# A change to a kernel

A Trainium2 kernel in Tile. Each change is traced through the code before it is run; then its result is given, and at the end why.

## The kernel

This version passes the check below. Parts that the changes do not touch are left out, as marked.

~~~python
import math
from contextlib import ExitStack
import concourse.bass as bass
import concourse.tile as tile
from concourse import mybir
from concourse._compat import with_exitstack
from concourse.masks import make_identity
FP = mybir.dt.float32
AF = mybir.ActivationFunctionType
ALU = mybir.AluOpType
AX = mybir.AxisListType
PSUM = bass.MemoryType.PSUM
P = 128
D = 512
NC = D // P
XH, XHD = 16, 32
IMG = 257
CHUNK = 512
# ... lines 19 to 21 left out
GH = 2
NG = SH // GH
GW = GH * SHD
# ... lines 25 to 30 left out
def general_block(ctx: ExitStack, tc: tile.TileContext, a: dict, out: bass.AP):
# ... lines 32 to 34 left out
    small = ctx.enter_context(tc.tile_pool(name="small", bufs=3))
    aw = ctx.enter_context(tc.tile_pool(name="aw", bufs=2))
    ps_a = ctx.enter_context(tc.tile_pool(name="ps_a", bufs=3, space=PSUM))
    ps_o = ctx.enter_context(tc.tile_pool(name="ps_o", bufs=1, space=PSUM))
    def bank(name, shape=(P, 512)):
        return ps_a.tile(list(shape), FP, tag="a", name=name)
# ... lines 41 to 48 left out
    def inv_sqrt(dst, src):
        m, n = src.shape
        nc.gpsimd.tensor_tensor(dst, src, neghalf[:m, :n], op=ALU.pow)
# ... lines 52 to 68 left out
        for nm in "qkv":
# ... lines 70 to 80 left out
    with ExitStack() as xs:
        ps_s = xs.enter_context(tc.tile_pool(name="ps_x", bufs=1, space=PSUM))
        wp = xs.enter_context(tc.tile_pool(name="xw", bufs=4))
        xc = xs.enter_context(tc.tile_pool(name="xc", bufs=1))
        rowp = xs.enter_context(tc.tile_pool(name="rowp", bufs=2))
        blk = xs.enter_context(tc.tile_pool(name="blk", bufs=2))
        krp = xs.enter_context(tc.tile_pool(name="krp", bufs=3))
        wide = xs.enter_context(tc.tile_pool(name="wide", bufs=3))
        vp_ = xs.enter_context(tc.tile_pool(name="vp_", bufs=5))
        spill = xs.enter_context(tc.tile_pool(name="spill", bufs=1, space=bass.MemoryType.DRAM))
        def load_w(nm):
            t = wp.tile([P, NC, D], FP, tag="w", name=f"w_{nm}")
            nc.sync.dma_start(out=t, in_=a[nm])
            return t
# ... lines 95 to 107 left out
        blocks, tiles = [], []
        m = -(-IMG // 3)
        blocks.append(("img", 0, IMG, [(o, min(m, IMG - o)) for o in range(0, IMG, m)]))
        for l0 in range(IMG, n_ctx, CHUNK):
            n = min(CHUNK, n_ctx - l0)
            blocks.append(("txt", l0, n, [(o, min(P, n - o)) for o in range(0, n, P)]))
        for b, (part, _, _, ts) in enumerate(blocks):
            for j, (o, m) in enumerate(ts):
                tiles.append((b, part, o, m))
        NB, NT = len(blocks), len(tiles)
        firsts = {"img": 0, "txt": len(blocks[0][3])}
        lasts = {"img": firsts["txt"] - 1, "txt": NT - 1}
        widest = {"img": blocks[0][3][0][1], "txt": P}
        tile0 = [0]
        for blk_ in blocks:
            tile0.append(tile0[-1] + len(blk_[3]))
        def row_groups(ts):
            got = []
# ... lines 126 to 131 left out
        ctx_sb, kraw, kdram = {}, {}, {}
        def load_ctx(b, again=""):
            _, l0, n, _ = blocks[b]
            t = blk.tile([P, NC, CHUNK], FP, tag="ctx", name=f"ctx{again}_{b}")
            nc.sync.dma_start(
                out=t[:, :, :n],
                in_=a["ctxT"][:, l0 : l0 + n].rearrange("(c p) l -> p c l", p=P),
            )
            ctx_sb[b] = t
        kw, vw, kb, vb = {}, {}, {}, {}
        qw = load_w("q_w")
# ... lines 143 to 163 left out
        nc.scalar.activation(qsq, q, AF.Square, accum_out=qss)
# ... lines 165 to 168 left out
        qn = xc.tile([P, D], FP, tag="qn", name="qn")
        nc.vector.scalar_tensor_tensor(qn, q, qr, nqw, ALU.mult, ALU.mult)
        qT = {}
        for part in ("img", "txt"):
# ... lines 173 to 179 left out
        sq = {}
        rinv = xc.tile([P, NT], FP, tag="rinv", name="rinv")
        def keys(b, o):
            part, _, n, _ = blocks[b]
            if o == 0:
                kraw[b] = krp.tile([P, NC, CHUNK], FP, tag="kraw", name=f"kraw_{b}")
                sq[b] = wide.tile([P, NC, CHUNK], FP, tag="wide", name=f"sq_{b}")
            kp = bank(f"kp_{b}_{o}")
            for c in range(NC):
                nc.tensor.matmul(
                    kp[:, :n],
                    lhsT=kw[part][:, c, o * P : (o + 1) * P],
                    rhs=ctx_sb[b][:, c, :n],
                    start=(c == 0),
                    stop=(c == NC - 1),
                )
            bias = kb[part][:, o : o + 1]
            nc.scalar.activation(kraw[b][:, o, :n], kp[:, :n], AF.Identity, bias=bias)
            nc.scalar.activation(sq[b][:, o, :n], kp[:, :n], AF.Square, bias=bias)
            if o == NC - 1:
                for w in (2, 1):
                    nc.gpsimd.tensor_tensor(
                        sq[b][:, :w, :n], sq[b][:, :w, :n], sq[b][:, w : 2 * w, :n], op=ALU.add
                    )
                kdram[b] = spill.tile([P, NC, n], FP, tag=f"kd_{b}", name=f"kd_{b}")
                nc.sync.dma_start(out=kdram[b], in_=kraw[b][:, :, :n])
        def key_norms(b):
            ts = blocks[b][3]
            sp = bank(f"ssq_{b}")
            for j, (o, m) in enumerate(ts):
                nc.tensor.matmul(
                    sp[:m, j : j + 1],
                    lhsT=sq[b][:, 0, o : o + m],
                    rhs=ones[:, 0:1],
                    start=True,
                    stop=True,
                )
            ms = small.tile([P, 4], FP, tag="ms", name=f"ms_{b}")
            for j0, j1, m in row_groups(ts):
                nc.vector.tensor_scalar(
                    ms[:m, j0:j1], sp[:m, j0:j1], 1.0 / D, 1e-6, ALU.mult, ALU.add
                )
                inv_sqrt(rinv[:m, tile0[b] + j0 : tile0[b] + j1], ms[:m, j0:j1])
        def scores(t, which):
            b, part, o, m = tiles[t]
            s = ps_s.tile([P, 4, CHUNK], FP, tag="s", name=f"s{which}_{t}")
            for g in range(NC):
                for i in range(4):
                    rows = slice(i * XHD, (i + 1) * XHD)
                    nc.tensor.matmul(
                        s[:m, i, g * P : (g + 1) * P],
                        lhsT=kraw[b][rows, g, o : o + m],
                        rhs=qT[part][rows, g, :],
                        start=True,
                        stop=True,
                    )
            return s
        mx, m_bc = {}, {}
        def largest(t):
            b, part, o, m = tiles[t]
            s = scores(t, "a")
            if t == firsts[part]:
                mx[part] = xc.tile([P, 4, CHUNK], FP, tag=f"mx_{part}", name=f"mx_{part}")
                nc.vector.tensor_scalar(mx[part][:m], s[:m], rinv[:m, t : t + 1], None, ALU.mult)
            else:
                nc.vector.scalar_tensor_tensor(
                    mx[part][:m], s[:m], rinv[:m, t : t + 1], mx[part][:m], ALU.mult, ALU.max
                )
        def query_max(part):
# ... lines 249 to 255 left out
            qm = small.tile([P, XH], FP, tag="qm", name=f"qm_{part}")
            nc.vector.tensor_reduce(qm, tp[:, :, :w], AX.X, ALU.max)
            dg = wide.tile([P, XH, P], FP, tag="wide", name=f"dg_{part}")
# ... lines 259 to 264 left out
            bp = ps_s.tile([P, 4, CHUNK], FP, tag="s", name=f"mb_{part}")
# ... lines 266 to 273 left out
            m_bc[part] = xc.tile([P, 4, CHUNK], FP, tag=f"mb_{part}", name=f"mb_{part}")
            nc.scalar.copy(m_bc[part], bp)
        vv = {}
        def values(t):
            b, part, o, m = tiles[t]
            vv[t] = vp_.tile([P, D], FP, tag="v", name=f"v_{t}")
            vp = bank(f"vp_{t}")
            for c in range(NC):
                nc.tensor.matmul(
                    vp[:m, :],
                    lhsT=ctx_sb[b][:, c, o : o + m],
                    rhs=vw[part][:, c, :],
                    start=(c == 0),
                    stop=(c == NC - 1),
                )
            nc.scalar.copy(vv[t][:m, :], vp[:m, :])
        LAG = 6
        slots = [(b, o) for b in range(NB) for o in range(NC)]
# ... lines 292 to 321 left out
        def load_keys(b):
            n = blocks[b][2]
            kraw[b] = krp.tile([P, NC, CHUNK], FP, tag="kraw", name=f"kback_{b}")
            nc.sync.dma_start(out=kraw[b][:, :, :n], in_=kdram[b])
        lsum, avp = {}, {}
        def weights(t):
            b, part, o, m = tiles[t]
            s = scores(t, "b")
            p = wide.tile([P, 4, CHUNK], FP, tag="wide", name=f"p_{t}")
            nc.vector.scalar_tensor_tensor(
                p[:m], s[:m], rinv[:m, t : t + 1], m_bc[part][:m], ALU.mult, ALU.subtract
            )
            nc.scalar.activation(p[:m], p[:m], AF.Exp)
            if t == firsts[part]:
                lsum[part] = xc.tile([P, 4, CHUNK], FP, tag=f"mx_{part}", name=f"l_{part}")
                nc.gpsimd.tensor_copy(lsum[part][:m], p[:m])
            else:
                nc.gpsimd.tensor_tensor(lsum[part][:m], lsum[part][:m], p[:m], op=ALU.add)
            return p
        def weigh(t, p):
            b, part, o, m = tiles[t]
            if t == firsts[part]:
                avp[part] = ps_o.tile([P, NC, P], FP, tag="o", name=f"av_{part}")
            for g in range(NC):
                for i in range(4):
                    hd = 4 * g + i
                    nc.tensor.matmul(
                        avp[part][i * XHD : (i + 1) * XHD, g, :],
                        lhsT=vv[t][:m, hd * XHD : (hd + 1) * XHD],
                        rhs=p[:m, i, g * P : (g + 1) * P],
                        start=(t == firsts[part] and g == 0),
                        stop=(t == lasts[part] and g == NC - 1),
                        skip_group_check=True,
                    )
        attT = {}
        def finish(part):
            w = widest[part]
            lp = bank(f"lsum_{part}")
# ... lines 360 to 382 left out
        ow = load_w("o_w")
# ... lines 384 to 404 left out
        nc.vector.tensor_tensor(att, attT["txt"], attT["img"], ALU.add)
# ... lines 406 to 410 left out
    ps_s = ctx.enter_context(tc.tile_pool(name="ps_s", bufs=2, space=PSUM))
# ... lines 412 to 442 left out
    for nm in ("shared_gate", "shared_up", "shared_down"):
# ... lines 444 to 455 left out
    def project(g):
        w = groups.pop(g)
        for nm in "qkv":
# ... lines 459 to 461 left out
        got = []
        for nm in "qk":
# ... lines 464 to 474 left out
            for k in range(GH):
                hd = g * GH + k
# ... lines 477 to 485 left out
        vp = bank(f"svp_{g}", (P, GW))
        for c in range(NC):
            nc.tensor.matmul(
                vp, lhsT=hT2[:, c, :], rhs=w["v"][0][:, c, :], start=(c == 0), stop=(c == NC - 1)
# ... lines 490 to 492 left out
        return (*got, v)
    def attend(g, qt, kt, v):
# ... lines 495 to 497 left out
        nm = small.tile([P, GH], FP, tag="snm", name=f"snm_{g}")
        nc.vector.tensor_reduce(nm, s, AX.X, ALU.max, negate=True)
        p = sa2.tile([P, GH, P], FP, tag="sp", name=f"sp_{g}")
        l = small.tile([P, GH], FP, tag="sl", name=f"sl_{g}")
        for k in range(GH):
            nc.scalar.activation(
                p[:, k, :], s[:, k, :], AF.Exp, bias=nm[:, k : k + 1], accum_out=l[:, k : k + 1]
            )
        rl = small.tile([P, GH], FP, tag="srl", name=f"srl_{g}")
        nc.vector.reciprocal(rl, l)
        tp = bank(f"spt_{g}", (P, GH, P))
# ... lines 509 to 511 left out
        nc.scalar.copy(pt, tp)
        o = bank(f"so_{g}", (P, GH, SHD))
# ... lines 514 to 518 left out
        for k in range(GH):
            hd = g * GH + k
            nc.vector.tensor_scalar(
                ao[:, :, hd * nb : (hd + 1) * nb, :].rearrange("s j b i -> s b j i"),
# ... lines 523 to 528 left out
    for g in range(NG):
        got = project(g)
# ... lines 531 to 540 left out
        if pending is not None:
            attend(*pending)
        pending = (g, *got)
# ... lines 544 to 561 left out
    before = sa.tile([P, E, E], FP, tag="before", name="before")
# ... lines 563 to 572 left out
    def top(t, n, k, name):
# ... lines 574 to 581 left out
        rank = small.tile([P, n], FP, tag=f"rank{n}", name=f"rank_{name}")
        nc.vector.tensor_reduce(rank, gt, AX.X, ALU.add)
        sel = small.tile([P, n], FP, tag=f"sel{n}", name=f"sel_{name}")
        nc.vector.tensor_scalar(sel, rank, float(k), None, ALU.is_lt)
        return sel
    lp = bank("gate_ps")
    for c in range(NC):
        nc.tensor.matmul(
            lp[:, :E], lhsT=hT3[:, c, :], rhs=gw[:, c, :], start=(c == 0), stop=(c == NC - 1)
        )
    prob = sa.tile([P, E], FP, tag="prob", name="prob")
    nc.scalar.activation(prob, lp[:, :E], AF.Sigmoid)
# ... lines 594 to 611 left out
    wsum = small.tile([P, 1], FP, tag="wsum", name="wsum")
    nc.vector.tensor_reduce(wsum, gate, AX.X, ALU.add)
    nc.vector.tensor_scalar(wsum, wsum, 1e-20, None, ALU.add)
    winv = small.tile([P, 1], FP, tag="winv", name="winv")
# ... lines 616 to 618 left out
    sp = ps_s.tile([P, 2, D], FP, tag="s", name="shared_ps")
    for k, nm in enumerate(("shared_gate", "shared_up")):
        for c in range(NC):
            nc.tensor.matmul(
                sp[:, k, :], lhsT=hT3[:, c, :], rhs=shared[nm][:, c, :], start=(c == 0), stop=(c == NC - 1)
            )
    ssig = sa.tile([P, D], FP, tag="ssig", name="ssig")
    nc.scalar.activation(ssig, sp[:, 0, :], AF.Sigmoid)
    nc.vector.tensor_tensor(ssig, ssig, sp[:, 0, :], ALU.mult)
    nc.vector.tensor_tensor(ssig, ssig, sp[:, 1, :], ALU.mult)
    sT = sa.tile([P, NC, P], FP, tag="sT", name="sT")
    def expert_up(e):
        w13, _ = experts[e]
# ... lines 632 to 642 left out
    def expert_down(e, hg):
        _, w2 = experts.pop(e)
        tp = bank(f"hgt_{e}", (P, 2, P))
# ... lines 646 to 648 left out
        nc.scalar.copy(ht, tp)
# ... lines 650 to 665 left out
    expert_down(*pending)
    res = sa.tile([P, D], FP, tag="res", name="res")
    nc.vector.tensor_tensor(res, acc, x2, ALU.add)
    nc.sync.dma_start(out=out, in_=res)
@with_exitstack
def fast_block(ctx: ExitStack, tc: tile.TileContext, a: dict, out: bass.AP, amiss: bass.AP):
    nc = tc.nc
# ... lines 673 to 679 stand in the diff
        return ps_a.tile(list(shape), FP, tag="a", name=name)
    x0 = const.tile([P, D], FP, tag="x0", name="x0")
    nc.sync.dma_start(out=x0, in_=a["x"])
    ident = const.tile([P, P], FP, tag="ident", name="ident")
    make_identity(nc, ident)
    ones = const.tile([P, P], FP, tag="ones", name="ones")
    nc.gpsimd.memset(ones, 1.0)
    neghalf = const.tile([P, 4], FP, tag="neghalf", name="neghalf")
    nc.gpsimd.memset(neghalf, -0.5)
    def inv_sqrt(dst, src):
        m, n = src.shape
        nc.gpsimd.tensor_tensor(dst, src, neghalf[:m, :n], op=ALU.pow)
    def layernorm(dst, src, name):
        st = small.tile([P, 6], FP, tag="ln_st", name=f"st_{name}")
        nc.vector.bn_stats(st, src)
        mv = small.tile([P, 2], FP, tag="ln_mv", name=f"mv_{name}")
        nc.vector.bn_aggr(mv, st)
        ve = small.tile([P, 1], FP, tag="ln_ve", name=f"ve_{name}")
        nc.vector.tensor_scalar(ve, mv[:, 1:2], 1e-5, None, ALU.add)
        rs = small.tile([P, 1], FP, tag="ln_rs", name=f"rs_{name}")
        inv_sqrt(rs, ve)
        return nc.vector.tensor_scalar(dst, src, mv[:, 0:1], rs, ALU.subtract, ALU.mult)
    def transpose4(dst, src, name):
        t = bank(f"tp_{name}", (P, NC, P))
        for c in range(NC):
            nc.tensor.transpose(t[:, c, :], src[:, c * P : (c + 1) * P], ident)
        nc.vector.tensor_copy(dst, t)
    def load_group(g):
        w = {}
        for nm in "qkv":
            t = aw.tile([P, 4, GW], FP, tag=f"w{nm}", name=f"w{nm}_{g}")
            nc.sync.dma_start(out=t, in_=a[f"w{nm}_codes"][g])
            s = aw.tile([P, GW], FP, tag=f"s{nm}", name=f"s{nm}_{g}")
# ... lines 713 to 715 left out
            )
            w[nm] = (t, s)
        return w
    groups = {}
    x1 = const.tile([P, D], FP, tag="x1", name="x1")
    x0ob = const.tile([P, D], FP, tag="x0ob", name="x0ob")
# ... lines 722 to 737 stand in the diff
            t = xc.tile([P, NC], FP, tag=f"col_{nm}", name=f"col_{nm}")
            src = a[nm]
            if len(src.shape) == 1:
                with nc.allow_non_contiguous_dma(reason="a column per chunk of 128 channels"):
                    nc.sync.dma_start(out=t, in_=src.rearrange("(c p) -> p c", p=P))
            else:
                nc.sync.dma_start(out=t, in_=src)
            return t
        blocks, tiles = [], []
        m = -(-IMG // 3)
        blocks.append(("img", 0, IMG, [(o, min(m, IMG - o)) for o in range(0, IMG, m)]))
        for l0 in range(IMG, n_ctx, CHUNK):
            n = min(CHUNK, n_ctx - l0)
            blocks.append(("txt", l0, n, [(o, min(P, n - o)) for o in range(0, n, P)]))
        for b, (part, _, _, ts) in enumerate(blocks):
            for o, m in ts:
                tiles.append((b, part, o, m))
        NB, NT = len(blocks), len(tiles)
        firsts = {"img": 0, "txt": len(blocks[0][3])}
        lasts = {"img": firsts["txt"] - 1, "txt": NT - 1}
        widest = {"img": blocks[0][3][0][1], "txt": P}
        tile0 = [0]
        for blk_ in blocks:
            tile0.append(tile0[-1] + len(blk_[3]))
        def row_groups(ts):
            got = []
            for j, (_, m) in enumerate(ts):
                if got and got[-1][2] == m:
                    got[-1][1] = j + 1
                else:
# ... lines 768 to 826 stand in the diff
                    lhsT=sq[b][:, 0, o : o + m],
                    rhs=ones[:, 0:1],
# ... lines 829 to 840 stand in the diff
            s = ps_s.tile([P, 4, CHUNK], FP, tag="s", name=f"s{which}_{t}")
            for g in range(NC):
                for i in range(4):
                    rows = slice(i * XHD, (i + 1) * XHD)
                    nc.tensor.matmul(
                        s[:m, i, g * P : (g + 1) * P],
                        lhsT=kraw[b][rows, g, o : o + m],
                        rhs=qT[part][rows, g, :],
                        start=True,
                        stop=True,
                    )
            return s
        mx, m_bc, qm = {}, {}, {}
        def largest(t, s):
# ... lines 855 to 861 stand in the diff
            else:
                nc.vector.scalar_tensor_tensor(
                    mx[part][:m], s[:m], rinv[:m, t : t + 1], mx[part][:m], ALU.mult, ALU.max
                )
        def query_max(part, name):
            w = widest[part]
            tp = ps_s.tile([P, XH, P], FP, tag="s", name=f"mt_{name}")
            flat = mx[part].rearrange("p i c -> p (i c)")
            for hd in range(XH):
                nc.tensor.transpose(
                    tp[:, hd, :w], flat[:w, hd * P : (hd + 1) * P], ident[:w, :w]
                )
# ... lines 874 to 882 stand in the diff
                bp = bank(f"mbp_{name}_{i}")
                nc.tensor.matmul(
                    bp,
                    lhsT=ones,
                    rhs=dg[:, 4 * i : 4 * i + 4, :].rearrange("p h q -> p (h q)"),
# ... lines 888 to 921 stand in the diff
            nc.scalar.activation(p[:m], p[:m], AF.Exp)
            return p, s
        def weigh(t, p, first, last):
            b, part, o, m = tiles[t]
            for g in range(NC):
                for i in range(4):
# ... lines 928 to 934 stand in the diff
                        skip_group_check=True,
                    )
        def add_up(lp, p, m, first, last):
            for i in range(4):
                nc.tensor.matmul(
                    lp[i * XHD : (i + 1) * XHD, :],
                    lhsT=ones[:m, :XHD],
                    rhs=p[:m, i, :],
                    start=first,
                    stop=last,
# ... lines 945 to 951 stand in the diff
        transpose4(hT, h, "hx")
        qp = bank("q_ps")
        for c in range(NC):
            nc.tensor.matmul(qp, lhsT=hT[:, c, :], rhs=qw[:, c, :], start=(c == 0), stop=(c == NC - 1))
        q = rowp.tile([P, D], FP, tag="h", name="q")
        nc.vector.tensor_tensor(q, qp, qb, ALU.add)
        qsq = rowp.tile([P, D], FP, tag="h", name="qsq")
        qss = small.tile([P, 1], FP, tag="qss", name="qss")
        nc.scalar.activation(qsq, q, AF.Square, accum_out=qss)
        qms = small.tile([P, 1], FP, tag="qms", name="qms")
# ... lines 962 to 970 stand in the diff
                qk, qn, 1.0 / math.sqrt(XHD), nk[part], ALU.mult, ALU.mult
# ... lines 972 to 1013 stand in the diff
        nc.vector.tensor_tensor(
            att_img.rearrange("p g q -> p (g q)"),
            avp["img"].rearrange("p g q -> p (g q)"),
            rl,
            ALU.mult,
        )
        vbs = small.tile([P, NC], FP, tag="vbs", name="vbs")
        nc.gpsimd.tensor_tensor(vbs, vb["img"], vb["txt"], op=ALU.add)
# ... lines 1022 to 1035 stand in the diff
        UP_TO_DATE = (2, 6)
        lsum = xc.tile([P, 4, CHUNK], FP, tag="ls", name="ls")
        def into_sums(t, p, first):
            m = tiles[t][3]
            if first:
                nc.gpsimd.tensor_copy(lsum[:m], p[:m])
            else:
                nc.gpsimd.tensor_tensor(lsum[:m], lsum[:m], p[:m], op=ALU.add)
        def open_epoch(name):
            avp["txt"] = ps_o.tile([P, NC, P], FP, tag="o", name=f"av_{name}")
            if "av" in kept:
                nc.tensor.matmul(
                    avp["txt"].rearrange("p g q -> p (g q)"),
                    lhsT=ident,
                    rhs=kept["av"],
                    start=True,
                    stop=False,
                    skip_group_check=True,
                )
        def add_kept(lp):
            if "l" in kept:
                nc.tensor.matmul(
                    lp, lhsT=ident, rhs=kept["l"], start=True, stop=False, skip_group_check=True
# ... lines 1059 to 1083 stand in the diff
                pend = None
# ... lines 1085 to 1114 stand in the diff
                groups[1] = load_group(1)
        k, p = pend
        lpt = bank("lpt")
        first = add_kept(lpt)
        add_up(lpt, lsum, P, first, False)
        add_up(lpt, p, tiles[k][3], False, True)
        weigh(k, p, False, True)
        rl = rowp.tile([P, D], FP, tag="h", name="rl_txt")
        att = xc.tile([P, NC, P], FP, tag="hT", name="attT")
        op = bank("o_ps")
        for c in range(NC):
            cs = slice(c * P, (c + 1) * P)
            nc.vector.reciprocal(rl[:, cs], lpt[:, cs])
            nc.vector.tensor_tensor(att[:, c, :], avp["txt"][:, c, :], rl[:, cs], ALU.mult)
            nc.vector.tensor_tensor(att[:, c, :], att[:, c, :], att_img[:, c, :], ALU.add)
            nc.tensor.matmul(op, lhsT=att[:, c, :], rhs=ow[:, c, :], start=(c == 0), stop=(c == NC - 1))
        nc.vector.tensor_tensor(x1, op, x0ob, ALU.add)
        q_new = query_max("txt", "end")
        ex = small.tile([P, XH], FP, tag="ex", name="ex_end")
        nc.vector.tensor_tensor(ex, q_new, qm["txt"], ALU.subtract)
        nc.vector.tensor_tensor(over, over, ex, ALU.max)
    ps_s = ctx.enter_context(tc.tile_pool(name="ps_s", bufs=2, space=PSUM))
    sa = ctx.enter_context(tc.tile_pool(name="sa", bufs=1))
    sa2 = ctx.enter_context(tc.tile_pool(name="sa2", bufs=2))
    ew = ctx.enter_context(tc.tile_pool(name="ew", bufs=WBUFS))
    ffp = ctx.enter_context(tc.tile_pool(name="ffp", bufs=2))
# ... lines 1141 to 1167 left out
    for nm in ("shared_gate", "shared_up", "shared_down"):
# ... lines 1169 to 1180 left out
    def project(g):
        w = groups.pop(g)
        for nm in "qkv":
# ... lines 1184 to 1186 left out
        got = []
        for nm in "qk":
            pp = bank(f"{nm}p_{g}", (P, GH, P))
# ... lines 1190 to 1199 left out
            for k in range(GH):
                hd = g * GH + k
                if nm == "q":
                    nc.vector.tensor_scalar(
                        t[:, k, :], pp[:, k, :], bq[:, hd : hd + 1], qscale, ALU.add, ALU.mult
                    )
                else:
                    nc.scalar.activation(
                        t[:, k, :], pp[:, k, :], AF.Identity, bias=bk[:, hd : hd + 1]
                    )
            got.append(t)
        vp = bank(f"svp_{g}", (P, GW))
        for c in range(NC):
            nc.tensor.matmul(
                vp, lhsT=hT2[:, c, :], rhs=w["v"][0][:, c, :], start=(c == 0), stop=(c == NC - 1)
            )
        v = sa2.tile([P, GW], FP, tag="sv", name=f"sv_{g}")
        nc.vector.tensor_tensor(v, vp, bv[:, g * GW : (g + 1) * GW], ALU.add)
        return (*got, v)
    def attend(g, qt, kt, v):
# ... lines 1220 to 1222 left out
        nm = small.tile([P, GH], FP, tag="snm", name=f"snm_{g}")
        nc.vector.tensor_reduce(nm, s, AX.X, ALU.max, negate=True)
        p = sa2.tile([P, GH, P], FP, tag="sp", name=f"sp_{g}")
        l = small.tile([P, GH], FP, tag="sl", name=f"sl_{g}")
        for k in range(GH):
            nc.scalar.activation(
                p[:, k, :], s[:, k, :], AF.Exp, bias=nm[:, k : k + 1], accum_out=l[:, k : k + 1]
            )
        rl = small.tile([P, GH], FP, tag="srl", name=f"srl_{g}")
        nc.vector.reciprocal(rl, l)
        tp = bank(f"spt_{g}", (P, GH, P))
# ... lines 1234 to 1236 left out
        nc.scalar.copy(pt, tp)
        o = bank(f"so_{g}", (P, GH, SHD))
# ... lines 1239 to 1243 left out
        for k in range(GH):
            hd = g * GH + k
            nc.vector.tensor_scalar(
                ao[:, :, hd * nb : (hd + 1) * nb, :].rearrange("s j b i -> s b j i"),
# ... lines 1248 to 1253 left out
    for g in range(NG):
        got = project(g)
# ... lines 1256 to 1265 left out
        if pending is not None:
            attend(*pending)
        pending = (g, *got)
# ... lines 1269 to 1282 left out
    top_over = small.tile([P, 1], FP, tag="top_over", name="top_over")
    nc.vector.tensor_reduce(top_over, over, AX.X, ALU.max)
    far = small.tile([P, 1], FP, tag="far", name="far")
    nc.vector.tensor_scalar(far, top_over, FAR, None, ALU.is_gt)
    n_far = bank("n_far")
# ... lines 1288 to 1293 left out
    before = sa.tile([P, E, E], FP, tag="before", name="before")
# ... lines 1295 to 1318 left out
    lp = bank("gate_ps")
# ... lines 1320 to 1350 left out
    sp = ps_s.tile([P, 2, D], FP, tag="s", name="shared_ps")
    for k, nm in enumerate(("shared_gate", "shared_up")):
# ... lines 1353 to 1361 left out
    def expert_up(e):
        w13, _ = experts[e]
# ... lines 1364 to 1374 left out
    def expert_down(e, hg):
        _, w2 = experts.pop(e)
# ... lines 1377 to 1401 left out
def tile_block(tc: tile.TileContext, a: dict, out: bass.AP):
    nc = tc.nc
    with tc.tile_pool(name="guard", bufs=1) as gp:
# ... lines 1405 to 1421 left out
    for nm in ("q_w", "k_w", "v_w", "k_img_w", "v_img_w", "o_w"):
        a[nm] = _rows(i[x_ + nm].T)
    for nm in ("q_b", "v_b", "v_img_b", "o_b", "norm_q_w", "norm_k_w", "norm_k_img_w"):
        a[nm] = i[x_ + nm]
    for nm in ("k_b", "k_img_b"):
        a[nm] = i[x_ + nm].reshape(NC, P).T
    for nm in "qkv":
# ... lines 1429 to 1433 left out
    for nm in ("bq", "bk"):
        a[nm] = i[s_ + nm].reshape(SH, SHD).T
    for nm in ("bv", "bo"):
# ... lines 1437 to 1443 left out
    for nm in ("shared_gate", "shared_up", "shared_down"):
# ... lines 1445 to 1463 left out
~~~

## The check

Each version is built for the chip and then run in the instruction-level simulator with its race detector on. The run must end, and the outputs must be finite and agree with the reference within bounds. A version can fail by a data race, a semaphore race, a deadlock, NaN or inf, wrong values, a read of memory that it has not written, or a refusal by the build. The simulator fills memory that was never written with NaN and refuses most reads of bytes that still belong to an earlier tile. Tile gives a tile its slot at its first write; tiles of one tag take their slots in the order in which the code first writes them, while other ready work may be reordered; a deadlock over slots is found when the kernel is built.

## Change 1, to the kernel above

~~~diff
--- before.py
+++ after.py
@@ -673,7 +673,6 @@
     n_ctx = a["ctxT"].shape[1]
     const = ctx.enter_context(tc.tile_pool(name="const", bufs=1))
     small = ctx.enter_context(tc.tile_pool(name="small", bufs=3))
-    aw = ctx.enter_context(tc.tile_pool(name="aw", bufs=2))
     ps_a = ctx.enter_context(tc.tile_pool(name="ps_a", bufs=3, space=PSUM))
     ps_o = ctx.enter_context(tc.tile_pool(name="ps_o", bufs=1, space=PSUM))
     def bank(name, shape=(P, 512)):
@@ -722,16 +721,14 @@
     over = const.tile([P, XH], FP, tag="over", name="over")
     with ExitStack() as xs:
         ps_s = xs.enter_context(tc.tile_pool(name="ps_x", bufs=1, space=PSUM))
-        wp = xs.enter_context(tc.tile_pool(name="xw", bufs=4))
         xc = xs.enter_context(tc.tile_pool(name="xc", bufs=1))
         rowp = xs.enter_context(tc.tile_pool(name="rowp", bufs=2))
-        blk = xs.enter_context(tc.tile_pool(name="blk", bufs=3))
-        krp = xs.enter_context(tc.tile_pool(name="krp", bufs=2))
-        wide = xs.enter_context(tc.tile_pool(name="wide", bufs=4))
-        mbp = xs.enter_context(tc.tile_pool(name="mbp", bufs=2))
-        vp_ = xs.enter_context(tc.tile_pool(name="vp_", bufs=5))
-        def load_w(nm):
-            t = wp.tile([P, NC, D], FP, tag="w", name=f"w_{nm}")
+        two = xs.enter_context(tc.tile_pool(name="two", bufs=2))
+        early = ExitStack()
+        ep = early.enter_context(tc.tile_pool(name="early", bufs=3, side="right"))
+        def early_tile(name):
+            return ep.tile([P, NC, D], FP, tag="e", name=name)
+        def load_w(nm, t):
             nc.sync.dma_start(out=t, in_=a[nm])
             return t
         def load_cols(nm):
@@ -768,59 +765,64 @@
                     got.append([j, j + 1, m])
             return got
         ctx_sb, kraw = {}, {}
+        HALF = CHUNK // 2
         def load_ctx(b):
-            _, l0, n, _ = blocks[b]
-            t = blk.tile([P, NC, CHUNK], FP, tag="ctx", name=f"ctx_{b}")
+            part, l0, n, _ = blocks[b]
+            t = two.tile([P, NC, CHUNK], FP, tag="ctx", name=f"ctx_{b}")
+            if part == "txt" and n < CHUNK:
+                nc.vector.memset(t[:, :, n:], 0.0)
             nc.sync.dma_start(
                 out=t[:, :, :n],
                 in_=a["ctxT"][:, l0 : l0 + n].rearrange("(c p) l -> p c l", p=P),
             )
             ctx_sb[b] = t
         kw, vw, kb, vb = {}, {}, {}, {}
-        kw["img"] = load_w("k_img_w")
+        kw["img"] = load_w("k_img_w", early_tile("w_k_img_w"))
         load_ctx(0)
         kb["img"] = load_cols("k_img_b")
-        qw = load_w("q_w")
-        rows4 = wide.tile([P, 4, CHUNK], FP, tag="wide", name="rows4")
+        qw = load_w("q_w", early_tile("w_q_w"))
+        rows4 = xc.tile([P, 4, CHUNK], FP, tag="ls", name="rows4")
         for k, nm in enumerate(("q_b", "norm_q_w", "norm_k_img_w", "norm_k_w")):
             nc.sync.dma_start(out=rows4[:, k, :], in_=a[nm].partition_broadcast(P))
         qb, nqw = rows4[:, 0, :], rows4[:, 1, :]
         nk = {"img": rows4[:, 2, :], "txt": rows4[:, 3, :]}
-        kw["txt"] = load_w("k_w")
+        vw["img"] = load_w("v_img_w", early_tile("w_v_img_w"))
+        kw["txt"] = load_w("k_w", xc.tile([P, NC, D], FP, tag="kw", name="w_k_w"))
         kb["txt"] = load_cols("k_b")
         load_ctx(1)
-        vw["txt"] = load_w("v_w")
+        vw["txt"] = load_w("v_w", xc.tile([P, NC, D], FP, tag="vw", name="w_v_w"))
         vb["img"] = load_cols("v_img_b")
         vb["txt"] = load_cols("v_b")
         nc.sync.dma_start(out=x0ob, in_=a["o_b"].partition_broadcast(P))
         nc.gpsimd.tensor_tensor(x0ob, x0ob, x0, op=ALU.add)
+        ow = load_w("o_w", xc.tile([P, NC, D], FP, tag="ow", name="w_o_w"))
         sq = {}
         rinv = xc.tile([P, NT], FP, tag="rinv", name="rinv")
-        def keys(b, o):
-            part, _, n, _ = blocks[b]
+        def img_keys(o):
+            n = blocks[0][2]
             if o == 0:
-                kraw[b] = krp.tile([P, NC, CHUNK], FP, tag="kraw", name=f"kraw_{b}")
-                sq[b] = wide.tile([P, NC, CHUNK], FP, tag="wide", name=f"sq_{b}")
-            kp = bank(f"kp_{b}_{o}")
+                kraw[0] = two.tile([P, NC, CHUNK], FP, tag="kraw", name="kraw_0")
+                sq[0] = xc.tile([P, NC, CHUNK], FP, tag="sq", name="sq_0")
+            kp = bank(f"kp_{o}")
             for c in range(NC):
                 nc.tensor.matmul(
                     kp[:, :n],
-                    lhsT=kw[part][:, c, o * P : (o + 1) * P],
-                    rhs=ctx_sb[b][:, c, :n],
+                    lhsT=kw["img"][:, c, o * P : (o + 1) * P],
+                    rhs=ctx_sb[0][:, c, :n],
                     start=(c == 0),
                     stop=(c == NC - 1),
                 )
-            bias = kb[part][:, o : o + 1]
-            nc.scalar.activation(kraw[b][:, o, :n], kp[:, :n], AF.Identity, bias=bias)
-            nc.scalar.activation(sq[b][:, o, :n], kp[:, :n], AF.Square, bias=bias)
+            bias = kb["img"][:, o : o + 1]
+            nc.scalar.activation(kraw[0][:, o, :n], kp[:, :n], AF.Identity, bias=bias)
+            nc.scalar.activation(sq[0][:, o, :n], kp[:, :n], AF.Square, bias=bias)
             if o == NC - 1:
                 for w in (2, 1):
                     nc.gpsimd.tensor_tensor(
-                        sq[b][:, :w, :n], sq[b][:, :w, :n], sq[b][:, w : 2 * w, :n], op=ALU.add
+                        sq[0][:, :w, :n], sq[0][:, :w, :n], sq[0][:, w : 2 * w, :n], op=ALU.add
                     )
-        def key_norms(b):
-            ts = blocks[b][3]
-            sp = bank(f"ssq_{b}")
+        def key_norms(b, js):
+            ts = [blocks[b][3][j] for j in js]
+            sp = bank(f"ssq_{b}_{js[0]}")
             for j, (o, m) in enumerate(ts):
                 nc.tensor.matmul(
                     sp[:m, j : j + 1],
@@ -829,12 +831,116 @@
                     start=True,
                     stop=True,
                 )
-            ms = small.tile([P, 4], FP, tag="ms", name=f"ms_{b}")
+            ms = small.tile([P, 4], FP, tag="ms", name=f"ms_{b}_{js[0]}")
+            t0 = tile0[b] + js[0]
             for j0, j1, m in row_groups(ts):
                 nc.vector.tensor_scalar(
                     ms[:m, j0:j1], sp[:m, j0:j1], 1.0 / D, 1e-6, ALU.mult, ALU.add
                 )
-                inv_sqrt(rinv[:m, tile0[b] + j0 : tile0[b] + j1], ms[:m, j0:j1])
+                inv_sqrt(rinv[:m, t0 + j0 : t0 + j1], ms[:m, j0:j1])
+        def quarters(w):
+            return {
+                (0, 0): w[:, 0:2, :HALF],
+                (0, 1): w[:, 0:2, HALF:],
+                (1, 0): w[:, 2:4, :HALF],
+                (1, 1): w[:, 2:4, HALF:],
+            }
+        right = {}
+        def weight_sums(kind, w):
+            q = quarters(w)
+            t = xc.tile([P, 3, 2, HALF], FP, tag=f"{kind}t", name=f"{kind}t")
+            t2, t3, t4 = (t[:, k, :, :] for k in range(3))
+            nc.vector.tensor_tensor(t3, q[1, 1], q[0, 1], ALU.subtract)
+            nc.vector.tensor_tensor(q[0, 1], q[0, 1], q[0, 0], ALU.subtract)
+            nc.vector.tensor_tensor(t2, q[1, 1], q[0, 1], ALU.subtract)
+            nc.vector.tensor_tensor(t4, q[1, 0], t2, ALU.subtract)
+            right[kind] = {1: q[0, 0], 2: q[1, 0], 3: q[1, 1], 4: t4, 5: q[0, 1], 6: t2, 7: t3}
+        left = {}
+        def ctx_sums(b):
+            q = quarters(ctx_sb[b])
+            t = xc.tile([P, 4, 2, HALF], FP, tag="xsum", name=f"xs_{b}")
+            s1, s2, s3, s4 = (t[:, k, :, :] for k in range(4))
+            sub = ALU.subtract
+            nc.gpsimd.tensor_tensor(s1, q[0, 1], q[1, 1], op=ALU.add)
+            nc.gpsimd.tensor_tensor(s2, s1, q[0, 0], op=sub)
+            nc.gpsimd.tensor_tensor(s4, q[1, 0], s2, op=sub)
+            nc.gpsimd.tensor_tensor(s3, q[0, 0], q[0, 1], op=sub)
+            left[b] = {1: q[0, 0], 2: q[1, 0], 3: s4, 4: q[1, 1], 5: s1, 6: s2, 7: s3}
+        vv, part_of, banks = {}, {}, {}
+        def product(kind, b, k, first):
+            x, w = left[b][k], right[kind][k]
+            if first:
+                banks[kind] = bank(f"{kind}p{k}_{b}", (P, 2, HALF))
+            t = banks[kind]
+            for h in range(2):
+                hs = slice(h * P, (h + 1) * P)
+                for c in range(2):
+                    lhs, rhs = (w[:, c, hs], x[:, c, :]) if kind == "k" else (x[:, c, hs], w[:, c, :])
+                    nc.tensor.matmul(
+                        t[:, h, :],
+                        lhsT=lhs,
+                        rhs=rhs,
+                        start=(first and h == 0 and c == 0),
+                        stop=(h == 1 and c == 1),
+                        skip_group_check=True,
+                    )
+            return t
+        def piece(kind, nm):
+            t = part_of[kind, nm] = xc.tile([P, 2, HALF], FP, tag=f"part_{kind}{nm == 'z'}", name=f"{kind}{nm}")
+            return t
+        def finish_quarter(kind, b, i, j, t, more):
+            if kind == "v":
+                dst = vv[b][:, 2 * i : 2 * i + 2, j * HALF : (j + 1) * HALF]
+                if more is None:
+                    nc.scalar.copy(dst, t)
+                else:
+                    nc.vector.tensor_tensor(dst, t, more, ALU.add)
+                return
+            for h in range(2):
+                o = 2 * j + h
+                dst = kraw[b][:, o, i * HALF : (i + 1) * HALF]
+                bias = kb["txt"][:, o : o + 1]
+                if more is None:
+                    nc.scalar.activation(dst, t[:, h, :], AF.Identity, bias=bias)
+                else:
+                    nc.vector.scalar_tensor_tensor(
+                        dst, t[:, h, :], bias, more[:, h, :], ALU.add, ALU.add
+                    )
+        def squares(b, i):
+            ks = slice(i * HALF, (i + 1) * HALF)
+            if i == 0:
+                sq[b] = xc.tile([P, NC, CHUNK], FP, tag="sq", name=f"sq_{b}")
+            nc.scalar.activation(sq[b][:, :, ks], kraw[b][:, :, ks], AF.Square)
+            for w in (2, 1):
+                nc.gpsimd.tensor_tensor(
+                    sq[b][:, :w, ks], sq[b][:, :w, ks], sq[b][:, w : 2 * w, ks], op=ALU.add
+                )
+        def step(b, k):
+            for kind in "kv":
+                if k == 1:
+                    if kind == "k":
+                        kraw[b] = two.tile([P, NC, CHUNK], FP, tag="kraw", name=f"kraw_{b}")
+                    else:
+                        vv[b] = two.tile([P, NC, D], FP, tag="v", name=f"v_{b}")
+                    nc.scalar.copy(piece(kind, "p1"), product(kind, b, 1, True))
+                elif k == 2:
+                    finish_quarter(kind, b, 0, 0, product(kind, b, 2, False), None)
+                elif k == 6:
+                    t = product(kind, b, 6, True)
+                    nc.vector.tensor_tensor(piece(kind, "z"), t, part_of[kind, "p1"], ALU.add)
+                elif k == 5:
+                    t = product(kind, b, 5, True)
+                    nc.vector.tensor_tensor(piece(kind, "w"), t, part_of[kind, "z"], ALU.add)
+                elif k == 3:
+                    finish_quarter(kind, b, 0, 1, product(kind, b, 3, False), part_of[kind, "z"])
+                elif k == 7:
+                    finish_quarter(kind, b, 1, 1, product(kind, b, 7, True), part_of[kind, "w"])
+                elif k == 4:
+                    finish_quarter(kind, b, 1, 0, product(kind, b, 4, False), part_of[kind, "z"])
+            if k == 3:
+                squares(b, 0)
+            if k == 4:
+                squares(b, 1)
         qT = {}
         def scores(t, which):
             b, part, o, m = tiles[t]
@@ -855,7 +961,7 @@
             b, part, o, m = tiles[t]
             if t == firsts[part]:
                 if part == "img":
-                    mx[part] = wide.tile([P, 4, CHUNK], FP, tag="wide", name="mx_img")
+                    mx[part] = early_tile("mx_img")
                 else:
                     mx[part] = xc.tile([P, 4, CHUNK], FP, tag="mx", name="mx_txt")
                 nc.vector.tensor_scalar(mx[part][:m], s[:m], rinv[:m, t : t + 1], None, ALU.mult)
@@ -874,9 +980,8 @@
             q_m = xc.tile([P, XH], FP, tag=f"qm_{name}", name=f"qm_{name}")
             nc.vector.tensor_reduce(q_m, tp[:, :, :w], AX.X, ALU.max)
             return q_m
-        def on_all(q_m, name):
-            dg = wide.tile([P, XH, P], FP, tag="wide", name=f"dg_{name}")
-            t = mbp.tile([P, 4, CHUNK], FP, tag="mb", name=f"mb_{name}")
+        def on_all(q_m, dst, name, d=None):
+            dg = two.tile([P, XH, P], FP, tag="p", name=f"dg_{name}")
             for i in range(4):
                 for hd in range(4 * i, 4 * i + 4):
                     nc.vector.tensor_scalar(dg[:, hd, :], ident, q_m[:, hd : hd + 1], None, ALU.mult)
@@ -888,34 +993,34 @@
                     start=True,
                     stop=True,
                 )
-                nc.scalar.copy(t[:, i, :], bp)
-            return t
-        vv = {}
-        def values(t):
-            b, part, o, m = tiles[t]
-            if part == "txt":
-                vv[t] = vp_.tile([P, D], FP, tag="v", name=f"v_{t}")
-            elif t == firsts[part]:
-                vimg = wide.tile([P, 4, CHUNK], FP, tag="wide", name="v_img")
-                for k in range(len(blocks[b][3])):
-                    vv[t + k] = vimg[:, k, :]
+                if d is not None:
+                    r = slice(i * XHD, (i + 1) * XHD)
+                    nc.vector.scalar_tensor_tensor(
+                        d[r, :], bp[r, :], -1.0, dst[r, i, :], ALU.mult, ALU.add
+                    )
+                nc.scalar.copy(dst[:, i, :], bp)
+            if d is not None:
+                nc.scalar.activation(d, d, AF.Exp)
+        def img_values(t):
+            _, _, o, m = tiles[t]
+            if t == 0:
+                vv[0] = early_tile("v_img")
             vp = bank(f"vp_{t}")
             for c in range(NC):
                 nc.tensor.matmul(
                     vp[:m, :],
-                    lhsT=ctx_sb[b][:, c, o : o + m],
-                    rhs=vw[part][:, c, :],
+                    lhsT=ctx_sb[0][:, c, o : o + m],
+                    rhs=vw["img"][:, c, :],
                     start=(c == 0),
                     stop=(c == NC - 1),
                 )
-            nc.scalar.copy(vv[t][:m, :], vp[:m, :])
+            nc.scalar.copy(vv[0][:m, t, :], vp[:m, :])
         lsum, avp = {}, {}
-        fresh = {"l": True, "av": True}
         kept = {}
         def weights(t):
             b, part, o, m = tiles[t]
             s = scores(t, "b")
-            p = wide.tile([P, 4, CHUNK], FP, tag="wide", name=f"p_{t}")
+            p = two.tile([P, 4, CHUNK], FP, tag="p", name=f"p_{t}")
             nc.vector.scalar_tensor_tensor(
                 p[:m], s[:m], rinv[:m, t : t + 1], m_bc[part][:m], ALU.mult, ALU.subtract
             )
@@ -928,7 +1033,7 @@
                     hd = 4 * g + i
                     nc.tensor.matmul(
                         avp[part][i * XHD : (i + 1) * XHD, g, :],
-                        lhsT=vv[t][:m, hd * XHD : (hd + 1) * XHD],
+                        lhsT=vv[b][:m, t - tile0[b], hd * XHD : (hd + 1) * XHD],
                         rhs=p[:m, i, g * P : (g + 1) * P],
                         start=(first and g == 0),
                         stop=(last and g == NC - 1),
@@ -945,7 +1050,7 @@
                     skip_group_check=True,
                 )
         for o in range(NC):
-            keys(0, o)
+            img_keys(o)
         h = rowp.tile([P, D], FP, tag="h", name="h_x")
         layernorm(h, x0, "x")
         hT = xc.tile([P, NC, P], FP, tag="hT", name="hT_x")
@@ -962,9 +1067,10 @@
         nc.vector.tensor_scalar(qms, qss, 1.0 / D, 1e-6, ALU.mult, ALU.add)
         qr = small.tile([P, 1], FP, tag="qr", name="qr")
         inv_sqrt(qr, qms)
-        qn = xc.tile([P, D], FP, tag="qn", name="qn")
+        qn = xc.tile([P, D], FP, tag="kept_l", name="qn")
         nc.vector.scalar_tensor_tensor(qn, q, qr, nqw, ALU.mult, ALU.mult)
-        keys(1, 0)
+        for t in range(tile0[1]):
+            img_values(t)
         for part in ("img", "txt"):
             qk = rowp.tile([P, D], FP, tag="h", name=f"qk_{part}")
             nc.vector.scalar_tensor_tensor(
@@ -972,42 +1078,50 @@
             )
             qT[part] = xc.tile([P, NC, P], FP, tag=f"qT_{part}", name=f"qT_{part}")
             transpose4(qT[part], qk, f"q_{part}")
-        vw["img"] = load_w("v_img_w")
+        key_norms(0, [0, 1, 2])
         load_ctx(2)
-        key_norms(0)
-        keys(1, 1)
+        ctx_sums(1)
+        weight_sums("k", kw["txt"])
+        weight_sums("v", vw["txt"])
+        step(1, 1)
         largest(0, scores(0, "a"))
-        keys(1, 2)
+        step(1, 2)
+        step(1, 6)
         largest(1, scores(1, "a"))
-        keys(1, 3)
+        step(1, 5)
         largest(2, scores(2, "a"))
+        step(1, 3)
+        step(1, 7)
+        qm["img"] = query_max("img", "img")
+        key_norms(1, [0, 1])
+        step(1, 4)
+        m_bc["img"] = early_tile("mb_img")
+        m_bc["txt"] = xc.tile([P, 4, CHUNK], FP, tag="mb", name="mb_txt")
+        on_all(qm["img"], m_bc["img"], "img")
+        ctx_sums(2)
         t1 = tile0[1]
         n1 = len(blocks[1][3])
-        values(t1)
-        qm["img"] = query_max("img", "img")
-        key_norms(1)
-        m_bc["img"] = on_all(qm["img"], "img")
-        for k in range(n1):
-            largest(t1 + k, scores(t1 + k, "a"))
-            if k + 1 < n1:
-                values(t1 + k + 1)
-        qm["txt"] = query_max("txt", "t0")
-        for t in range(tile0[1]):
-            values(t)
-        m_bc["txt"] = on_all(qm["txt"], "t0")
-        ow = load_w("o_w")
+        largest(t1, scores(t1, "a"))
+        key_norms(1, [2, 3])
         avp["img"] = ps_o.tile([P, NC, P], FP, tag="o", name="av_img")
         lp = None
-        got = None
-        for t in range(tile0[1] + 1):
-            nxt = weights(t) if t < tile0[1] else None
-            if got is not None:
-                k, m = t - 1, tiles[t - 1][3]
-                if lp is None:
-                    lp = bank("l_img")
-                add_up(lp, got[0], m, k == 0, k == lasts["img"])
-                weigh(k, got[0], k == 0, k == lasts["img"])
+        def img_weigh(t, p):
+            m = tiles[t][3]
+            add_up(lp, p, m, t == 0, t == lasts["img"])
+            weigh(t, p, t == 0, t == lasts["img"])
+        largest(t1 + 1, scores(t1 + 1, "a"))
+        got = weights(0)[0]
+        largest(t1 + 2, scores(t1 + 2, "a"))
+        lp = bank("l_img")
+        for t in range(1, tile0[1]):
+            nxt = weights(t)[0]
+            if t == 1:
+                largest(t1 + 3, scores(t1 + 3, "a"))
+            img_weigh(t - 1, got)
             got = nxt
+        qm["txt"] = query_max("txt", "t0")
+        step(2, 1)
+        img_weigh(lasts["img"], got)
         rl = rowp.tile([P, D], FP, tag="h", name="rl_img")
         nc.vector.reciprocal(rl, lp)
         att_img = xc.tile([P, NC, P], FP, tag="att_img", name="att_img")
@@ -1022,14 +1136,10 @@
         nc.gpsimd.tensor_tensor(
             att_img, att_img, vbs.unsqueeze(2).to_broadcast([P, NC, P]), op=ALU.add
         )
-        def close_epoch(name):
-            d = rowp.tile([P, D], FP, tag="h", name=f"dm_{name}")
-            for i in range(4):
-                r = slice(i * XHD, (i + 1) * XHD)
-                nc.vector.tensor_tensor(
-                    d[r, :], m_bc["txt"][r, i, :], m_new[r, i, :], ALU.subtract
-                )
-            nc.scalar.activation(d, d, AF.Exp)
+        step(2, 2)
+        on_all(qm["txt"], m_bc["txt"], "t0")
+        step(2, 6)
+        def close_epoch(name, d):
             for nm, src in (("l", lpt), ("av", avp["txt"].rearrange("p g q -> p (g q)"))):
                 kept[nm] = xc.tile([P, D], FP, tag=f"kept_{nm}", name=f"kept_{nm}_{name}")
                 nc.vector.tensor_tensor(kept[nm], src, d, ALU.mult)
@@ -1059,25 +1169,22 @@
                 )
             return "l" not in kept
         open_epoch("t0")
+        early.close()
+        aw = ctx.enter_context(tc.tile_pool(name="aw", bufs=2, side="right"))
         epoch_first = t1
         pend = None
-        switch = {}
-        for blk_i, e in enumerate(UP_TO_DATE):
-            switch[tile0[e + 1] - 1] = blk_i
         due = None
+        SLOTS = (((1,), (2,)), ((6,), ()), ((5,), (3,)), ((7,), (4,)))
         for t in range(t1, NT):
             b, part, o, m = tiles[t]
             j = t - tile0[b]
-            if b + 1 < NB:
-                keys(b + 1, j)
-            if t >= t1 + n1:
-                values(t)
-            if j == 0 and b > 1:
-                key_norms(b)
-            if j == 0 and b + 2 < NB and b > 1:
-                load_ctx(b + 2)
-            if j == 0 and b == 1:
-                load_ctx(3)
+            front, back = SLOTS[j] if b + 1 < NB else ((), ())
+            if b == 1:
+                front, back = ((), (5,), (), (7,))[j], ((), (3,), (), (4,))[j]
+            for k in front:
+                step(b + 1, k)
+            if b > 1 and j == 1:
+                key_norms(b, [2, 3])
             if due == t:
                 k, p = pend
                 weigh(k, p, False, True)
@@ -1085,30 +1192,42 @@
                 lpt = bank(f"lpt_{t}")
                 first = add_kept(lpt)
                 add_up(lpt, lsum, P, first, True)
-                close_epoch(f"{t}")
-                m_bc["txt"] = m_new
+                close_epoch(f"{t}", d)
                 open_epoch(f"{t}")
                 epoch_first = t
                 due = None
             p, s = weights(t)
             if t >= t1 + n1:
                 largest(t, s)
-            if t != NT - 1:
-                into_sums(t, p, t == epoch_first)
             if pend is not None:
                 k, pk = pend
                 weigh(k, pk, "av" not in kept and k == epoch_first, False)
             pend = (t, p)
-            if t in switch:
+            for k in back:
+                step(b + 1, k)
+            if due == t + 1:
+                d = rowp.tile([P, D], FP, tag="h", name=f"dm_{t}")
+                on_all(q_new, m_bc["txt"], f"t{t}", d)
+            if j == 3:
+                if b + 1 < NB:
+                    key_norms(b + 1, [0, 1])
+                if b + 2 < NB:
+                    ctx_sums(b + 2)
+                if b + 3 < NB:
+                    load_ctx(b + 3)
+            if j == 0 and b == 1:
+                load_ctx(3)
+            if t != NT - 1:
+                into_sums(t, p, t == epoch_first)
+            if j == len(blocks[b][3]) - 1 and b in UP_TO_DATE:
                 q_new = query_max("txt", f"t{t}")
-                if switch[t] == 0:
+                if b == UP_TO_DATE[0]:
                     nc.vector.tensor_tensor(over, q_new, qm["txt"], ALU.subtract)
                 else:
                     ex = small.tile([P, XH], FP, tag="ex", name=f"ex_{t}")
                     nc.vector.tensor_tensor(ex, q_new, qm["txt"], ALU.subtract)
                     nc.vector.tensor_tensor(over, over, ex, ALU.max)
                 qm["txt"] = q_new
-                m_new = on_all(q_new, f"t{t}")
                 due = t + 2
             if b == NB - 4 and j == 0:
                 groups[0] = load_group(0)
~~~

### Trace

1. Hunks in order.
- The `aw` pool leaves the top of the block. Pools `xw`, `blk`, `krp`, `wide`, `mbp` and `vp_` go; `two` (bufs=2, tags ctx, kraw, v, p) and `early` (bufs=3, tag e, right side) come.
- `load_ctx` gains a memset of the tail. Weights go to early or `xc` tiles.
- `keys` becomes `img_keys`. `key_norms` takes a tile list.
- New: `weight_sums`, `ctx_sums`, `product`, `finish_quarter`, `squares`, `step`.
- `on_all` writes into a given tile and may form `d`. `values` becomes `img_values`; `vv` is indexed by block.
- The schedule is rewritten. `early.close()` precedes a right-side `aw`. The main loop gets `SLOTS`, and `m_bc["txt"]` is rewritten in place.

2. Is the seven-product algebra right? With A the context (rows l) and B the weight, context quarters are keyed (channel half, l half), so A11=q00, A12=q10, A21=q01, A22=q11. `s1`=A21+A22, `s2`=s1-A11, `s4`=A12-s2, `s3`=A11-A21.
For B: `t3`=B22-B12, q01 becomes T1=B12-B11, `t2`=B22-T1, `t4`=B21-t2, the negative of the usual T4.
z=P1+P6 and w=P5+z. Quarter (0,0)=P1+P2; (0,1)=P5+P3+z; (1,1)=P7+w; (1,0)=P7+P4+z, the flipped sign of `t4` making the plus correct. All four match Winograd's form.

3. Orientation. For k, `lhsT=w[:, c, hs]` gives 128 output channels by 256 positions, stored at `o = 2 * j + h`, columns `i*HALF`. For v, positions are partitions, stored at rows `2*i+h`, columns `j*HALF`. `weigh` reads `vv[b][:m, t - tile0[b], ...]`, which agrees. The k bias enters once per quarter; the v bias still enters through `vbs`.

4. PSUM bits. Only h=0,c=0 of a first product has start. It clears the 2 KiB bank; h=0,c=1 adds; h=1,c=0 meets clear bits and overwrites; c=1 adds. Product 2 then adds on set bits after p1 is copied out. The Trainium skill's PSUM page states add where the bit is set and overwrite where clear, and allows a synchronised read mid-group. `(P, 2, HALF)` fp32 is exactly one bank. Sound.

5. Banks of tag "a", three slots. Pairs stay open over 1→2, 5→3 and 7→4. Between 7 and 4 of block 1 comes `key_norms(1, [0, 1])`: two plus one. At `step(2, 1)`, `l_img` is live too: three exactly. The next calls are `img_weigh`, the reciprocal that frees `lp`, and `step(2, 2)`; `on_all(..."t0")` comes after them.
Main loop: j=0 opens 1 and closes 2 before the `on_all` at `due == t + 1`. `lpt` at j=1 meets product 6 and the bank of `key_norms(b, [2, 3])`, already consumed. j=2 closes 5/3 and j=3 closes 7/4 before `key_norms`. No cycle. PSUM total is 3+1+4=8 banks.

6. Slots of `two`.
- ctx: ctx_2 replaces ctx_0 after `img_keys` and `img_values`. ctx_3 at b=1,j=0 replaces ctx_1 after `step(1, 4)`. ctx_4 at b=1,j=3 follows back step (2,4). Middle trip b=4: load of 7 replaces 5 after `step(5, 4)`.
- kraw and v: does `vv[3]`, requested at b=2,j=0 front, need v_1 while tile t1+3 is still pending? Its first write is in `step(3, 2)`, a back step, after `weigh(k, pk...)`. Product 1 writes only the piece. The slot is free by then.
- p: p_t takes p_{t-2}, whose weigh and sum are earlier. `dg` before the due tile takes p_{t-1} after its weigh; the due trip weighs p_t before allocating again. The image trips 0, 1, 2 follow the same pattern.

7. The bufs=1 tags. `xsum` of b+2 is written at j=3 after product 4 of b+1. p1 and w share a tag: w is written in step 5 after step 6 read p1; the next p1 follows step 7. z is last read in step 4. `sq` of b+1 is first written at j=2 back (j=1 for block 2, after `key_norms(1, [2, 3])` before the loop), and `key_norms(b, [2, 3])` runs at j=1. Tag "ls" holds rows4 until both qk, lsum after. "kept_l" holds qn first.

8. Early pool. Three weights, then v_img takes a slot once `img_keys` is done, mx_img after the q projection, mb_img after `img_values`. That is three live at most. All reads precede `early.close()`, and `early` is the last opened pool, so it closes cleanly. `aw` is opened before any `load_group`.

9. Epoch change. `on_all(q_new, m_bc["txt"], ..., d)` stands after `weights(due-1)`, so that tile uses the old maximum and `weights(due)` the new. Per i, `d[r]` is old minus new, read before `scalar.copy` overwrites `dst[:, i]`; exp follows. `close_epoch` scales both sums by it. `into_sums(due-1)` precedes `add_up`. One operand is PSUM, one SBUF, both starting at partition 32i: legal for VectorE.

10. Reads before writes. `key_norms(1, [0, 1])` reads sq's first half, written in step 3. rinv of tiles 2 and 3 is written at j=1 before `weights` at j=2. A short text block has its tail zeroed, so 256-wide products read defined bytes. With a last block of fewer than four tiles, would `blocks[b][3][j]` for js=[2, 3] go out of range? `n_ctx` is set by the inputs, which are not printed. A block of 511 keeps four tiles; nothing printed shows a shorter one.

11. Space in KiB. `xc`: ls, kw, vw, ow, sq 40; kt, vt 12; xsum 8; pieces 8; mx, mb 16; six 2 KiB tiles 12; total 96. `two` 64, `rowp` 4, `early` 24, const about 9: 197 plus small tiles, against about 208. `aw` later takes early's place with six weight and six scale tiles whose width is in left-out lines; at GW=128 about 15. It fits.

12. Weighing. No cycle, stale read or algebra fault appears. The riskiest new access is the reuse of v_1's slot by v_3 with a pending weigh, closed by the back placement of `step(b + 1, 2)`. The remaining doubt is the last block's tile count. The forecast is a pass.

Verdict before the run: it passes the check (chance of passing: 77 in 100).

### Result

The version passed the check. It also gave the right result on a Trainium2 chip.

## Why change 1 passed

A near version deadlocked:

~~~text
DeadlockException: Deadlock detected!
Tile ctx_3_796 (needed by I-797, InstDMACopy from kernel.py::774) is waiting for a slot of tag 'ctx' of pool 'two' (bufs=2); all of that tag's slots are held by ctx_1_119, ctx_2_243.
Tile xs_2_468 (needed by I-469, InstTensorTensor from kernel.py::864) is waiting for a slot of tag 'xsum' of pool 'xc' (bufs=1); all of that tag's slots are held by xs_1_245.
Tile kw_343 (needed by I-344, InstTensorTensor from kernel.py::933) is waiting for a slot of tag 'kw' (without tag= or offset=, a tile's tag is its name) of pool 'xc' (bufs=1); all of that tag's slots are held by w_k_w_115.
[cut]
~~~

From that version to this one (the hunks that bear on the fault; 2 others are left out):

~~~diff
--- before.py
+++ after.py
@@ -887,5 +887,5 @@
             return t
         def piece(kind, nm):
-            t = part_of[kind, nm] = xc.tile([P, 2, HALF], FP, tag=f"{kind}{nm}", name=f"{kind}{nm}")
+            t = part_of[kind, nm] = xc.tile([P, 2, HALF], FP, tag=f"part_{kind}{nm == 'z'}", name=f"{kind}{nm}")
             return t
         def finish_quarter(kind, b, i, j, t, more):
~~~

The easiest place to break is the pool tag of the small tiles made by `piece`. They come from `xc` (bufs=1), which also holds the text weights under `tag="kw"` and `tag="vw"` for the whole text part.

In the near version the tag was `f"{kind}{nm}"`. For kind "k" and nm "w" that spells "kw". The message names the pair: `kw_343` waits for tag 'kw', held by `w_k_w_115`. `step(1, 5)` asks for that piece, while `step(1, 3)` and every later block still read quarters of `w_k_w` through `right["k"]` (products 7 and 4 read `t3` and `t4`, which lie in the separate tile of tag "kt"). The weight's release lies behind the piece's own write, a cycle. "vw" would collide in the same way. The waits of `xs_2_468` and `ctx_3_796` likely only follow, since the remaining block-1 products read `xs_1` and `ctx_1`.

Here `tag=f"part_{kind}{nm == 'z'}"` gives four names that match no weight. p1 and w share one slot safely: step 6 reads p1 before step 5 writes w, and step 7 reads w before the next block's p1. The rule, that one tag shares bufs slots and a new tile waits while all of them are held, is shown by the message.

The trace in hindsight. Step 7 decided most: it showed that p1 and w can share one slot. It did not compare the piece tags with `tag="kw"` and `tag="vw"` in the same pool, the exact collision of the near version. Step 12 named the reuse of v_1's slot as the riskiest access; that closes soundly, but it is not where the near version broke. Recounted, step 11's sum with `early` holds: 96 + 64 + 4 + 24 + 9 = 197 KiB, and step 5's PSUM sum is 3 + 1 + 4 = 8 banks. Step 10's doubt about a short last block is settled for the tested inputs only. Step 11's `aw` figure rested on an assumed GW of 128.

To carry over. When a change builds pool tags from an f-string, expand every value and compare the names with all other tags of that pool; with bufs=1, a match with a tile whose later reads lie behind the new tile's own write is a build deadlock.
